# A change to a kernel

A Trainium2 kernel in raw Bass. Each change is traced through the code before it is run; then its result is given, and at the end why.

## The inputs

From the reference program:

~~~python
kernel_name = 'mk_adaln_d1_jaxref_r4_7f7c75'
~~~

The reference program's inputs, by name, type and shape:

~~~text
L0_attn_x: float32 [2, 1024, 512]
L0_attn_Wk: float32 [64, 512]
L0_attn_Wv: float32 [64, 512]
L0_attn_Wo: float32 [512, 64]
L0_attn_Wts: float32 [512, 512]
L0_attn_gate: float32 [512]
L0_attn_time_decay: float32 [64]
L0_attn_time_first: float32 [64]
L0_attn_ln_w: float32 [512]
L0_attn_ln_b: float32 [512]
L0_ffn_Wr: float32 [512, 32]
L0_ffn_Wg: float32 [32, 512, 352]
L0_ffn_Wu: float32 [32, 512, 352]
L0_ffn_Wd: float32 [32, 352, 512]
L0_ffn_Wsg: float32 [512, 1408]
L0_ffn_Wsu: float32 [512, 1408]
L0_ffn_Wsd: float32 [1408, 512]
L0_ffn_Wse: float32 [512, 1]
L0_c: float32 [2, 512]
L0_wmod: float32 [512, 3072]
~~~

## The kernel

This version passes the check below. Parts that the changes do not touch are left out, as marked.

~~~python
from contextlib import ExitStack
import concourse.bass as bass
from concourse import mybir
F32 = mybir.dt.float32
F32R = mybir.dt.float32r
U32 = mybir.dt.uint32
ALU = mybir.AluOpType
ACT = mybir.ActivationFunctionType
AX = mybir.AxisListType
P = 128
LN_EPS = 1e-5
GATE_FLOOR = 0.25
# ... lines 13 to 17 left out
        self.sem, self.at, self.n = sem, start, 0
    def loop(self, var, per):
        self.start, self.per = self.at + self.n, per
        self.at, self.n = self.start + var * per, 0
    def end(self, times):
        assert self.n == self.per, (self.sem, self.n, self.per)
        self.at, self.n = self.start + self.per * times, 0
# ... lines 25 to 31 left out
def build(nc, x, Wk, Wv, Wo, Wts, gate, time_decay, time_first, ln_w, ln_b,
          Wr, Wg, Wu, Wd, Wsg, Wsu, Wsd, Wse, c_in, wmod, out):
    B, T, H = x.shape
    S = Wk.shape[0]
    E, _, F = Wg.shape
    FS = Wsg.shape[1]
    C = H // P
    NT = B * T // P
    BT = T // P
    HB = BT // 2
    GT = 4
# ... lines 43 to 47 left out
    PARTS = [FS // P - 3 * PC, PC, PC, PC]
# ... lines 49 to 51 left out
    assert (H, S, C, CAP * 2, BT, NP, FS % P, HB, PARTS[0]) == (512, 64, 4, P, 8, 16, 0, GT, 2)
    h2_dram = nc.dram_tensor("h2_rows", (B * T, H), F32, kind="Internal").ap()
    ye_dram = nc.dram_tensor("expert_rows", (E * CAP, H), F32, kind="Internal").ap()
    x_rows = x.rearrange("b (i p) h -> p (b i) h", p=P)
# ... lines 56 to 59 left out
    with ExitStack() as ctx:
        def sb(name, shape, dt=F32, scope=ctx):
            return scope.enter_context(nc.sbuf_tensor(name, shape, dt))
        def sems(names):
            return [ctx.enter_context(nc.semaphore(n)) for n in names.split()]
        xres = sb("xres", [P, NT, H])
# ... lines 66 to 91 left out
        with pa:
            xhat = sb("xhat", [P, BT, H], F32, pa)
# ... lines 94 to 100 left out
            kvW = sb("kvW", [P, C, P], F32, pa)
            kE = sb("kE", [S, GW], F32, pa)
            vV = sb("vV", [S, GW], F32, pa)
            states_all = sb("states", [P, 2, GW], F32, pa)
            woT = sb("woT", [S, B, H], F32, pa)
            cols = sb("cols", [P, 24], F32, pa)
# ... lines 107 to 109 left out
            wcol = sb("wcol", [S, 4], F32, pa)
            kvbias = sb("kvbias", [S, 2], F32, pa)
# ... lines 112 to 115 left out
            mv1 = sb("mv1", [P, BT, 2], F32, pa)
            mvx = sb("mvx", [P, 2, 2], F32, pa)
            mvh = sb("mvh", [P, 2, 2], F32, pa)
            ve = sb("ve", [P, BT], F32, pa)
            vex = sb("vex", [P, 2], F32, pa)
            veh = sb("veh", [P, 2], F32, pa)
            neg_half = sb("neg_half", [P, BT], F32, pa)
            neg_one = sb("neg_one", [P, BT], F32, pa)
            eps = sb("eps", [P, BT], F32, pa)
# ... lines 125 to 127 left out
            neg1 = sb("neg1", [P, BT], F32, pa)
            rs = sb("rs", [P, BT], F32, pa)
            rsx = sb("rsx", [P, 2], F32, pa)
            nbx = sb("nbx", [P, 2], F32, pa)
            nb = sb("nb", [P, BT], F32, pa)
            rsh = sb("rsh", [P, 2], F32, pa)
        stage = [h2T[:, k, :, :] for k in range(3)]
        wtsT = h2T[:, 3, :, :]
        woN = ho[:, 0, 0:C * S].rearrange("p (c s) -> p c s", c=C)
# ... lines 137 to 141 left out
        kvT = mx[:, 2, :].rearrange("p (c m) -> p c m", c=C)
        partial = states_all
        states = states_all[0:S, :, :]
# ... lines 145 to 203 left out
        (rows_zero, const_ok, cols_in, kv_in, wo_in, wr_in, stage_in0, stage_in1, stage_in2,
         col_full, col_ok, exp_ok, silu_c_ok, wts_scaled, kvW_ok, bias_full, kvb_ok,
# ... lines 206 to 208 left out
         vef_ok, vex_ok, veh_ok, rsf_ok, rsx_ok, rsh_ok, dve_self, pool_self) = sems(
             "rows_zero const_ok cols_in kv_in wo_in wr_in stage_in0 stage_in1 stage_in2 "
             "col_full col_ok exp_ok silu_c_ok wts_scaled kvW_ok bias_full kvb_ok "
# ... lines 212 to 214 left out
             "vef_ok vex_ok veh_ok rsf_ok rsx_ok rsh_ok dve_self pool_self")
        (w_in, sg_exp, rb_ok, shift_ok, ex_ok, pos_full, mask_ok, scan_ok, route_ok,
# ... lines 217 to 220 left out
         gu_in, dn_in, y_in0, y_in1, y_in2, y_used, y_first, y_read, y_sum, final_ok, out_done) = sems(
             "w_in sg_exp rb_ok shift_ok ex_ok pos_full mask_ok scan_ok route_ok "
             "picked_ok ids_ok at_ok ones_ok tok_full tab_ok slotw_ok nb_ok nbx_ok nbh_ok hn_ok xrow_ok "
             "whi_ok wlo_ok xhi_ok xlo_ok g_full silu_ok u_full "
             "prod_ok phi_ok plo_ok d_full0 d_full1 d_used0 d_used1 x_acc "
             "xg_in et_full et_taken eg_full esilu_ok eprod_ok ey_full ye_ok ye_sent ye_free "
             "gu_in dn_in y_in0 y_in1 y_in2 y_used y_first y_read y_sum final_ok out_done")
        x_in = [sems(f"x_in{b}{h}")[0] for b in range(B) for h in range(2)]
        stage_in = (stage_in0, stage_in1, stage_in2)
        h2_sent = (h2_sent0, h2_sent1, h2_sent2)
        d_full, d_used, y_in = (d_full0, d_full1), (d_used0, d_used1), (y_in0, y_in1, y_in2)
        GATE, LNW, LNB, CC, TD, TF = 0, 4, 8, 12, 20, 21
        M_CA, M_SA, M_SB, M_CB, M_GA, M_GB = range(6)
        BLOCK = [1, 0, 3, 4, 2, 5]
        STAGE = [1, 2, 1, 2, 0, 1]
        VECTORS = [M_CA, M_SA, "wsa", M_SB, M_CB, M_GA, M_GB]
        MOD_AT, WSA_AT, KVB_AT = 32, 96, 112
# ... lines 238 to 243 stand in the diff
        egB, euB, etB, eyB = bank[0:4]
        T_BANKS = (0, 1, 6)
        t_full = {k: sems(f"t_full{k}")[0] for k in T_BANKS}
        t_taken = {k: sems(f"t_taken{k}")[0] for k in T_BANKS}
        s_bank, s_full, s_taken = bank[2:4], (s_full0, s_full1), (s_taken0, s_taken1)
# ... lines 249 to 257 stand in the diff
                turns.append(("xn", t - 1))
            if t >= 6:
                turns.append(("h2", t - 6))
            if t == 7:
                turns += [("spread", 1, K_A), ("spread", 1, K_B)]
            return turns
        def late(t):
            return {4: [("wo", 0), ("wo", 1), ("spread", 0, K_1CB), ("spread", 0, K_SB)],
                    6: [("spread", 0, K_GB), ("spread", 1, K_GB)],
                    14: [("spread", 1, K_1CB)]}.get(t, [])
        def scan_group(t):
# ... lines 269 to 275 stand in the diff
                LATE_TURN = len(TURNS)
            TURNS += before_mixer(t) + amid(t) + late(t)
            PRODUCTS += [("mixer", t)] if t < NT else []
            PRODUCTS += [("project", t - 5)] if 0 <= t - 5 < NT else []
            PRODUCTS += [("kv", scan_group(t))] if scan_group(t) is not None else []
            PRODUCTS += [("router", router_group(t))] if router_group(t) is not None else []
        turn_at, turns_in = {}, dict.fromkeys(T_BANKS, 0)
        for q, t in enumerate(TURNS):
# ... lines 284 to 289 left out
        def turn_taken(eng, t):
            k, n = turn_at[t]
            eng.wait_ge(t_taken[k], n + 1)
# ... lines 293 to 305 left out
        def source(t):
            return FIRST[t % BT]
        def rows_ready(eng, b, i):
            eng.wait_ge((xhat_ok, xrow_ok)[b], ROWS[b].index(i) + 1)
        def xslot(b, s):
            return s if b == 0 else FIRST.index(s)
# ... lines 312 to 332 left out
        def load_shared(sp, p, parts=range(3)):
            lo, n = P * sum(PARTS[:p]), PARTS[p]
            for w in parts:
                if w < 2:
                    sp.dma_start(wguN[:, w, :, 0:n * P], (wsg_v, wsu_v)[w][:, :, lo:lo + n * P]).then_inc(w_in, 16)
                else:
                    sp.dma_start(wdN[:, 0:n, :], Wsd[lo:lo + n * P, :].rearrange("(f p) h -> p f h", p=P)).then_inc(w_in, 16)
        with nc.Block() as block:
            @block.sync
            def _(sp):
                sp.wait_ge(rows_zero, 1)
                for src, r in ((gate, GATE), (ln_w, LNW), (ln_b, LNB)):
                    sp.dma_start(rows[r:r + C, :], src.rearrange("(c p) -> c p", p=P)).then_inc(cols_in, 16)
                sp.dma_start(rows[CC:CC + B * C, :], c_in.rearrange("b (c p) -> (b c) p", p=P)).then_inc(cols_in, 16)
                for src, r in ((time_decay, TD), (time_first, TF)):
# ... lines 348 to 362 stand in the diff
                    sp.wait_ge(part_full, VECTORS.index(j - 2) + 1)
                    load_mod(j)
                turn_full(sp, ("wts", C - 1))
                load_mod(4)
                sp.wait_ge(part_full, VECTORS.index(M_SB) + 1)
                load_mod(5)
                load_x(1, 1)
                load_x(1, 0)
# ... lines 371 to 384 left out
                def load_gate_up(j):
                    for e in range(2):
                        for w, src in enumerate((Wg, Wu)):
# ... lines 388 to 416 left out
                for g in range(NG):
                    for m in range(GT):
# ... lines 419 to 423 left out
                        sp.dma_start(out_rows[:, i, :], xres[:, i, :]).then_inc(out_done, 16)
                sp.wait_ge(out_done, 16 * NT)
            @block.gpsimd
            def _(pool):
# ... lines 428 to 437 left out
                own.tick(3)
                pool.wait_ge(pool_self, own.tick())
                gp.affine_select(out=ident[:, :], in_=ident[:, :], compare_op=ALU.not_equal, fill=1.0,
# ... lines 441 to 448 stand in the diff
                    at = slice(t % 2, t % 2 + 1)
                    gp.tensor_tensor(rsx[:, at], vex[:, at], neg_half[:, 0:1], ALU.pow).then_inc(rsx_ok, 1)
                def out_rstd(t):
# ... lines 452 to 454 left out
                    at = slice(t % 2, t % 2 + 1)
                    gp.tensor_tensor(rsh[:, at], veh[:, at], neg_half[:, 0:1], ALU.pow).then_inc(rsh_ok, 1)
                def mix_rows(t):
                    b, i = divmod(t, BT)
# ... lines 459 to 461 left out
                    elif t == 2:
                        pool.wait_ge(kvW_ok, C)
                        pool.wait_ge(bias_full, 1)
                    elif t == 1:
                        turn_full(pool, ("kv",))
                    if i == 0:
                        turn_taken(pool, ("spread", b, K_A))
                    rows_ready(pool, b, i)
                    gp.tensor_tensor(r, xhat[:, xslot(b, i), :], bc[:, PLACE[K_A], :], ALU.mult).then_inc(pool_self, 1)
                    if i == 0:
                        turn_taken(pool, ("spread", b, K_B))
                    pool.wait_ge(pool_self, own.tick())
                    gp.tensor_tensor(r, r, bc[:, PLACE[K_B], :], ALU.add).then_inc(mix_ok, 1)
                def h2_rows(t):
                    b, i = divmod(t, BT)
                    pool.wait_ge(ho_ok, t + 1)
# ... lines 478 to 485 stand in the diff
                        mixed_rstd(t)
                    if 0 <= t - 5 < NT:
                        out_rstd(t - 5)
                    if t + 1 < NT:
                        mix_rows(t + 1)
# ... lines 491 to 499 stand in the diff
                link(gp.iota(iota_i[:, :], [[1, E]], base=0, channel_multiplier=0))
                link(gp.tensor_copy(iota_e[:, :], iota_i[:, :]))
                link(gp.iota(tok_id[:, :], [[P, NT]], base=0, channel_multiplier=1))
# ... lines 503 to 524 left out
                def close(i):
                    pool.wait_ge(y_sum, i + 1)
                    gp.tensor_tensor(xres[:, i, :], xres[:, i, :], acc[i % NACC][:, :], ALU.add).then_inc(y_used, 1)
# ... lines 528 to 540 left out
            def _(act):
# ... lines 542 to 544 left out
                def take(t):
# ... lines 546 to 550 left out
                    if kind == "wts":
                        a.activation(wtsT[:, t[1], :], src[:, :], ACT.Copy).then_inc(t_taken[k], 1)
                    elif kind == "kv":
                        a.activation(kvT, wide, ACT.Copy).then_inc(t_taken[k], 1)
                    elif kind == "wo":
                        a.activation(woT[:, t[1], :], src[0:S, :], ACT.Copy).then_inc(t_taken[k], 1)
                    elif kind == "spread":
# ... lines 558 to 560 left out
                        else:
                            dst = bc[:, PLACE[what], :]
                            if b and what in (K_A, K_B):
                                act.wait_ge(mix_ok, b * BT)
                            elif b and what == K_1CB:
                                act.wait_ge(ho_ok, b * BT)
                            elif b:
                                act.wait_ge(h2_ok, b * BT)
                        a.activation(dst, src[:, :], ACT.Copy).then_inc(t_taken[k], 1)
                    elif kind == "h":
# ... lines 571 to 573 left out
                        a.activation(hT[:, n % 2, 0, :, :], wide, ACT.Copy).then_inc(hi_ok, 1)
                    elif kind == "xn":
                        g, i = divmod(t[1], GT)
                        if g and i == 0:
                            product_full(act, ("kv", g - 1))
                        a.activation(xnT[:, :, i * P:(i + 1) * P], wide, ACT.Copy).then_inc(t_taken[k], 1)
                    else:
# ... lines 581 to 586 left out
                        b = t[1] // BT
                        for c in range(C):
                            ins = a.activation(h2T[:, g, c, i * P:(i + 1) * P], src[:, c * P:(c + 1) * P], ACT.Identity,
                                               scale=dcol[:, b, K_1CB, c:c + 1], bias=dcol[:, b, K_SB, c:c + 1])
                        ins.then_inc(t_taken[k], 1)
                def next_rows(i):
                    act.wait_ge(nb_ok, 1 if i >= HB else 2)
                    s = xslot(1, i)
                    act.wait_ge(mix_ok, s + 1)
                    turn_full(act, ("h", FIRST.index(s)))
                    a.activation(xhat[:, s, :], xres[:, BT + i, :], ACT.Identity, scale=rs[:, i:i + 1], bias=nb[:, i:i + 1]).then_inc(xrow_ok, 1)
                def norm_mixed(t):
                    r, at = mx[:, t % 3, :], slice(t % 2, t % 2 + 1)
                    act.wait_ge(rsx_ok, t + 1)
                    act.wait_ge(vex_ok, 2 * t + 2)
                    a.activation(nbx[:, at], negx[:, at], ACT.Copy, scale=rsx[:, at]).then_inc(nbx_ok, 1)
                    act.wait_ge(nbx_ok, t + 1)
                    a.activation(r, r, ACT.Identity, scale=rsx[:, at], bias=nbx[:, at]).then_inc(xn_ok, 1)
                def norm_out(t):
                    at = slice(t % 2, t % 2 + 1)
                    act.wait_ge(rsh_ok, t + 1)
                    act.wait_ge(veh_ok, 2 * t + 2)
                    a.activation(nbh[:, at], negh[:, at], ACT.Copy, scale=rsh[:, at]).then_inc(nbh_ok, 1)
# ... lines 610 to 617 left out
                    act.wait_ge(nbh_ok, t + 1)
                    a.activation(ho[:, t % 3, :], xres[:, t, :], ACT.Identity, scale=rsh[:, at], bias=nbh[:, at]).then_inc(hn_ok, 1)
                def part_out(n):
                    act.wait_ge(part_full, n + 1)
# ... lines 622 to 632 stand in the diff
                    product_full(act, ("kv", g))
                    if g:
                        act.wait_ge(st_ok, g)
                    a.activation(kE[:, :], s_bank[k][0:S, :], ACT.Tanh, scale=0.5, bias=kvbias[:, 0:1]).then_inc(e_tanh, 1)
                    a.activation(vV[:, :], s_bank[k][S:2 * S, :], ACT.Identity, bias=kvbias[:, 1:2]).then_inc(s_taken[k], 1)
                    act.wait_ge(e_tanh, g + 1)
                    a.activation(kE[:, :], kE[:, :], ACT.Exp, scale=wcol[:, 2:3], bias=wcol[:, 2:3]).then_inc(e_fac, 1)
                def logits_out(g):
                    k, _ = product_at(("router", g))
                    product_full(act, ("router", g))
                    a.activation(logits[:, g * GT:(g + 1) * GT, :].rearrange("p i r -> p (i r)"),
                                 s_bank[k][:, 0:GT * R], ACT.Copy).then_inc(s_taken[k], 1)
                def sigma_exp(g):
                    product_taken(act, ("router", g))
                    at = slice(g * GT, (g + 1) * GT)
                    a.activation(sigma[:, at], logits[:, at, E], ACT.Exp, scale=-1.0).then_inc(sg_exp, 1)
                def exps(g):
                    act.wait_ge(shift_ok, g + 1)
                    at = slice(g * GT, (g + 1) * GT)
                    a.activation(probs[:, at, :], probs[:, at, :], ACT.Exp).then_inc(ex_ok, 1)
                def split_first(f):
                    if f == 0:
                        act.wait_ge(w_in, 48)
                    if f < NC0:
                        a.activation(wguH[f][:, :, :, :], wgu0[:, :, :, f * P:(f + 1) * P], ACT.Copy).then_inc(whi_ok, 1)
                        return
                    for q in range(NC0):
                        ins = a.activation(wdH[q][:, :], wd0[:, q, :], ACT.Copy)
                    ins.then_inc(whi_ok, 1)
                def split_weights(p, f):
# ... lines 663 to 665 left out
                    a.activation(wguH[f][:, :, :, :], wguN[:, :, :, f * P:(f + 1) * P], ACT.Copy).then_inc(whi_ok, 1)
                def split_down(p):
                    for q in range(2):
                        act.wait_ge(d_full[q], p * NG * GT // 2)
                    for f in range(PARTS[p]):
                        ins = a.activation(wdH[f][:, :], wdN[:, f, :], ACT.Copy)
                    ins.then_inc(whi_ok, 1)
                def split_group(p, g):
                    act.wait_ge(u_full, chunk(p, g, 0) + 1)
                    if p == 0:
                        turn_taken(act, ("h2", g * GT + GT - 1))
                        act.wait_ge(wlo_ok, splits(1, 0))
                    for c in range(C):
                        a.activation(xsH[:, c, :], h2T[:, g, c, :], ACT.Copy).then_inc(xhi_ok, 1)
# ... lines 680 to 686 left out
                def prod_hi(p, g, f):
# ... lines 688 to 690 left out
                    a.activation(prodH[f][:, :], src[:, :], ACT.Copy).then_inc(phi_ok, 1)
                def pair_rows(j):
                    act.wait_ge(et_full, 2 * j + 1)
                    a.activation(xeT[:, :, :], etB[:, :].rearrange("p (c m) -> p c m", c=C), ACT.Copy).then_inc(et_taken, 1)
# ... lines 695 to 699 left out
                def pair_turned(j):
                    act.wait_ge(et_full, 2 * j + 2)
                    for c, (lo, n) in enumerate(FC):
                        ins = a.activation(epT[0:n, c, :], etB[0:n, c * P:(c + 1) * P], ACT.Copy)
                    ins.then_inc(et_taken, 1)
                def pair_out(j):
                    act.wait_ge(ey_full, j + 1)
                    act.wait_ge(ye_free, j + 1)
                    a.activation(ye[:, :], eyB[:, :], ACT.Copy).then_inc(ye_ok, 1)
                def combine_front(g, m):
# ... lines 710 to 713 left out
                    a.activation(acc[i % NACC][:, :], yg[i % NY][:, 0, :], ACT.Copy, scale=slotw[:, i, 0:1]).then_inc(y_first, 1)
# ... lines 715 to 722 left out
                                pair_out(j)
                            if j + 1 < NP:
                                pair_rows(j + 1)
                act.wait_ge(col_ok, 1)
# ... lines 727 to 745 stand in the diff
                    for q in before_mixer(t):
                        take(q)
                    if g >= 0 and s == 0:
                        split_group(0, g)
                    if g >= 0 and s in (1, 2):
# ... lines 751 to 760 stand in the diff
                        norm_mixed(t)
                    if t == BT - 1:
                        scale_weights(1)
                    if 0 <= t - 5 < NT:
# ... lines 765 to 767 left out
                    for k in {5: (0,), 6: (1,), 7: (2, 3), 8: (4, 5), 9: (6,), 10: (7,)}.get(t, ()):
                        next_rows(ROWS[1][k])
                    if scan_group(t) is not None:
                        decay_factor(scan_group(t))
                    for q in late(t):
                        take(q)
# ... lines 774 to 778 left out
                for u, (p, g) in enumerate(UNITS):
# ... lines 780 to 804 left out
            def _(dve):
                v = nc.vector
                own = Tally(dve_self)
                dve.sem_inc(silu_ok, 1)
                dve.sem_inc(plo_ok, 1)
                dve.sem_inc(x_acc, 2)
                def link(ins):
# ... lines 812 to 831 stand in the diff
                    dve.wait_ge(hi_ok, n + 1)
                    v.tensor_tensor(hT[:, n % 2, 1, :, :], bank[k][:, :].rearrange("p (c m) -> p c m", c=C),
                                    hT[:, n % 2, 0, :, :].bitcast(F32), ALU.subtract).then_inc(t_taken[k], 1)
                def scale_weights(b):
                    for c in range(C):
                        dve.wait_ge(wts_hi, b * C + c + 1)
                        v.scalar_tensor_tensor(wtsL[:, c, :], wtsT[:, c, :], dcol[:, b, K_1CA, c:c + 1],
                                               wtsH[:, c, :].bitcast(F32), ALU.mult, ALU.subtract).then_inc(wts_lo, 1)
                dk = lambda kind: dcol[:, :, kind, :].rearrange("p b c -> p c b")
                g1 = gcol[:, 1, :].rearrange("p (c a) -> p c a", a=1).to_broadcast([P, C, B])
                modp = lambda j, n: modb[:, MOD_AT + j * C * B:MOD_AT + (j + n) * C * B]
# ... lines 843 to 848 left out
                v.tensor_copy(cols[:, :], modb[:, 0:24]).then_inc(col_ok, 1)
# ... lines 850 to 854 left out
                link(v.tensor_scalar(gcol[:, 1, :], ecol[:, 0:C], -1.0, 1.0, ALU.mult, ALU.add))
                link(v.tensor_scalar(wcol[:, 2:3], wcol[:, 1:2], -0.5, None, ALU.mult))
                v.tensor_tensor(cT[:, :, 0:B], cols[:, CC:CC + B * C].rearrange("p (b c) -> p c b", b=B),
                                ecol[:, C:C + B * C].rearrange("p (b c) -> p c b", b=B), ALU.mult).then_inc(silu_c_ok, 1)
# ... lines 859 to 867 stand in the diff
                v.tensor_scalar(dk(K_1CA), modc[:, M_CA, :, :], 1.0, None, ALU.add).then_inc(sa_ok, 1)
# ... lines 869 to 888 stand in the diff
                    link(v.tensor_scalar(tmpc[:, 0, :, :], modc[:, src, :, :], 0.0, 2.0, ALU.is_ge, ALU.mult))
                    link(v.tensor_scalar(tmpc[:, 1, :, :], tmpc[:, 0, :, :], -1.0, None, ALU.add))
                    link(v.tensor_scalar(tmpc[:, 2, :, :], modc[:, src, :, :], -1.0, GATE_FLOOR, ALU.mult, ALU.max))
                    link(v.tensor_tensor(tmpc[:, 2, :, :], tmpc[:, 2, :, :], modc[:, src, :, :], ALU.max))
                    return v.tensor_tensor(dk(kind), tmpc[:, 1, :, :], tmpc[:, 2, :, :], ALU.mult)
                def derive_gb():
# ... lines 895 to 907 left out
                def mix_front(t):
# ... lines 909 to 918 left out
                    at = slice(t % 2, t % 2 + 1)
                    v.tensor_tensor(negx[:, at], mvx[:, t % 2, 0:1], neg_one[:, 0:1], ALU.mult).then_inc(vex_ok, 1)
                    v.tensor_tensor(vex[:, at], mvx[:, t % 2, 1:2], eps[:, 0:1], ALU.add).then_inc(vex_ok, 1)
                def residual_sum(t):
                    k, _ = product_at(("project", t))
                    product_full(dve, ("project", t))
                    v.tensor_tensor(xres[:, t, :], s_bank[k][:, :], xres[:, t, :], ALU.add).then_inc(s_taken[k], 1)
                    product_taken(dve, ("project", t))
                    link(v.bn_stats(st6[:, :], xres[:, t, :]))
# ... lines 928 to 930 left out
                    at = slice(t % 2, t % 2 + 1)
                    v.tensor_tensor(negh[:, at], mvh[:, t % 2, 0:1], neg_one[:, 0:1], ALU.mult).then_inc(veh_ok, 1)
                    v.tensor_tensor(veh[:, at], mvh[:, t % 2, 1:2], eps[:, 0:1], ALU.add).then_inc(veh_ok, 1)
                def scale_rows(t):
                    if t % BT == 0:
                        turn_taken(dve, ("spread", t // BT, K_1CB))
                    turn_full(dve, ("h2", t))
                    v.tensor_tensor(ho[:, t % 3, :], ho[:, t % 3, :], bc[:, PLACE[K_1CB], :], ALU.mult).then_inc(ho_ok, 1)
                def kv_scan(g):
                    dve.wait_ge(e_fac, g + 1)
                    product_taken(dve, ("kv", g))
# ... lines 942 to 944 left out
                    v.tensor_tensor_scan(states[:, g % 2, :], wcol[:, 0:1].to_broadcast([S, GW]), kE[:, :],
# ... lines 946 to 965 left out
                def lo_group(p, g, chunks=range(C)):
                    for c in chunks:
# ... lines 968 to 978 left out
                def down(p, g, m):
                    n, i = tile(p, g, m), g * GT + m
                    dve.wait_ge(d_full[m % 2], n // 2 + 1)
                    if p == len(PARTS) - 1:
# ... lines 983 to 987 left out
                        v.tensor_tensor(acc[i % NACC][:, :], acc[i % NACC][:, :], gate_b[:, i // BT, :], ALU.mult).then_inc(y_sum, 1)
                        if g == NG - 1:
                            dve.wait_ge(y_sum, i + 1)
                            v.tensor_tensor(xres[:, i, :], xres[:, i, :], acc[i % NACC][:, :], ALU.add).then_inc(final_ok, 1)
# ... lines 992 to 994 left out
                    v.scalar_tensor_tensor(y[:, :], dB[m % 2][:, :], sigma[:, i:i + 1], gate_b[:, i // BT, :],
                                           ALU.mult, ALU.mult).then_inc(d_used[m % 2], 1)
                    dve.wait_ge(d_used[m % 2], n // 2 + 2)
                    v.tensor_tensor(xres[:, i, :], xres[:, i, :], y[:, :], ALU.add).then_inc(x_acc, 1)
                def sigma_of(g):
                    at = slice(g * GT, (g + 1) * GT)
# ... lines 1001 to 1005 left out
                def shifted_logits(g):
                    at = slice(g * GT, (g + 1) * GT)
# ... lines 1008 to 1010 left out
                def top_experts(g):
                    at, tiles = slice(g * GT, (g + 1) * GT), range(g * GT, (g + 1) * GT)
# ... lines 1013 to 1097 left out
                for t in range(STEPS):
                    g, s = divmod(t - FFN_FROM, GT)
                    if 1 < t + 1 < NT:
                        h_lo(t + 1)
# ... lines 1102 to 1114 left out
                        next_shift(1)
                    if t == 7:
                        next_shift(0)
                    if t < NT:
                        mix_front(t)
                    if 0 <= t - 5 < NT:
                        residual_sum(t - 5)
                    if t == BT - 1:
                        scale_weights(1)
                    if t >= 7:
                        scale_rows(t - 7)
                    if g >= 0 and s == 3:
                        top_experts(g)
                    if t == 8:
# ... lines 1129 to 1131 left out
                        first_lo(NC0)
                    if t == 4:
                        derive()
                    if 3 <= t <= 6:
# ... lines 1136 to 1144 stand in the diff
                        derive_gb()
                scale_rows(NT - 1)
                down(0, EARLY - 1, 2)
                lo_group(0, EARLY)
# ... lines 1149 to 1154 left out
                for u, (p, g) in enumerate(UNITS):
# ... lines 1156 to 1194 left out
                    if ahead:
                        lo_group(*UNITS[u + 1], chunks=range(0, C // 2))
# ... lines 1197 to 1206 left out
                    if ahead:
                        lo_group(*UNITS[u + 1], chunks=range(C // 2, C))
# ... lines 1209 to 1215 left out
            def _(pe):
                mm = nc.tensor
# ... lines 1218 to 1221 left out
                mm.transpose(modb[:, 0:24], rows, ident[0:24, 0:24]).then_inc(col_full, 1)
                def turn(t):
                    kind = t[0]
                    k, n = turn_at[t]
                    if n:
                        pe.wait_ge(t_taken[k], n)
                    dst = bank[k]
                    if kind == "spread":
                        if t[2] in (K_A, K_B):
                            pe.wait_ge(spread_ok, 1)
                        else:
                            pe.wait_ge(mod_ok, 2 if t[2] == K_GB else 1)
                        for c in range(C):
                            ins = mm.matmul(dst[:, c * P:(c + 1) * P], dcol[:, t[1], t[2], c:c + 1].to_broadcast([P, P]),
                                            ident[:, :], start=True, stop=True)
                        ins.then_inc(t_full[k], 1)
                        return
                    if kind == "wts":
                        pe.wait_ge(wts_scaled, C)
                        src = [stage[0][:, c, t[1] * P:(t[1] + 1) * P] for c in range(C)]
                    elif kind == "wo":
                        pe.wait_ge(wo_scaled, (t[1] + 1) * C)
                        src, dst = [woS[:, c, t[1], :] for c in range(C)], dst[0:S, :]
                    else:
                        if kind == "kv":
                            pe.wait_ge(kv_in, 32)
                            r = kvN
                        elif kind == "h":
                            b, i = t[1] // BT, source(t[1])
                            rows_ready(pe, b, i)
                            r = xhat[:, xslot(b, i), :]
                        elif kind == "xn":
                            pe.wait_ge(xn_ok, t[1] + 1)
                            r = mx[:, t[1] % 3, :]
                        else:
                            pe.wait_ge(hn_ok, t[1] + 1)
                            r = ho[:, t[1] % 3, :]
                        src = [r[:, c * P:(c + 1) * P] for c in range(C)]
                    for c in range(C):
                        ins = mm.transpose(dst[:, c * P:(c + 1) * P], src[c], ident[:, :])
                    ins.then_inc(t_full[k], 1)
                def vector_product(n):
                    j = VECTORS[n]
                    if n == 0:
                        pe.wait_ge(silu_c_ok, 1)
                    if n > 1:
                        pe.wait_ge(part_ok, n - 1)
                    if j == "wsa":
                        pe.wait_ge(sa_ok, 1)
                        for q in range(C):
                            turn_taken(pe, ("wts", q))
                        vec, mat = saT, wtsT
                    else:
                        uses = [k for k in range(j + 1) if STAGE[k] == STAGE[j]]
                        pe.wait_ge(stage_in[STAGE[j]], 16 * (len(uses) + (STAGE[j] == 0)))
                        vec, mat = cT, stage[STAGE[j]]
                    for k in range(C):
                        ins = mm.matmul(partb[n % 2][k * Q:(k + 1) * Q, :], vec[:, k, :], mat[:, k, :], start=True, stop=True)
                    ins.then_inc(part_full, 1)
                def vector_columns(n):
# ... lines 1282 to 1286 left out
                    if n == 3:
                        pe.wait_ge(kvb_ok, 1)
                    for cc in range(C):
                        at = (WSA_AT if j == "wsa" else MOD_AT + j * C * B) + cc * B
                        ins = mm.matmul(modb[:, at:at + B], partial[:, n % 2, cc * P:(cc + 1) * P], pick[:, :], start=True, stop=True)
# ... lines 1292 to 1297 left out
                def mixer(t):
                    k = product_bank(("mixer", t))
                    turn_taken(pe, ("h", t))
                    hi, lo, n = hT[:, t % 2, 0, :, :], hT[:, t % 2, 1, :, :], 0
                    for c in range(C):
                        if t % BT == 0:
                            pe.wait_ge(wts_lo, t // BT * C + c + 1)
                        for l, r in ((hi, wtsH), (hi, wtsL), (lo, wtsH)):
                            ins = mm.matmul(s_bank[k][:, :], l[:, c, :], r[:, c, :], start=(n == 0), stop=(n == 3 * C - 1))
                            n += 1
                    ins.then_inc(s_full[k], 1)
                def keys_values(g):
                    k = product_bank(("kv", g))
                    for i in range(GT):
                        turn_taken(pe, ("xn", g * GT + i))
                    if g == 0:
                        pe.wait_ge(kvW_ok, C)
                    for c in range(C):
                        ins = mm.matmul(s_bank[k][:, :], kvW[:, c, :], xnT[:, c, :], start=(c == 0), stop=(c == C - 1))
                    ins.then_inc(s_full[k], 1)
                def project(t):
# ... lines 1319 to 1321 left out
                    if t % BT == 0:
                        turn_taken(pe, ("wo", t // BT))
                    mm.matmul(s_bank[k][:, :], states[:, g % 2, i * P:(i + 1) * P], woT[:, t // BT, :],
                              start=True, stop=True).then_inc(s_full[k], 1)
                def router(g, tiles):
# ... lines 1327 to 1330 left out
                    for i in tiles:
                        turn_taken(pe, ("h2", g * GT + i))
                        for c in range(C):
                            ins = mm.matmul(s_bank[k][:, i * R:(i + 1) * R], h2T[:, g, c, i * P:(i + 1) * P], wrN[:, c, :],
# ... lines 1335 to 1337 left out
                def half(p, g, f, w):
# ... lines 1339 to 1342 left out
                    for c in range(C):
# ... lines 1344 to 1347 left out
                        for l, r in ((wguH, xsH), (wguL, xsH), (wguH, xsL)):
                            ins = mm.matmul(bk[:, :], l[f][:, w, c, :], r[:, c, :], start=(k == 0), stop=(k == 3 * C - 1))
                            k += 1
                    ins.then_inc(full, 1)
                def down_chunks(p, g, m, fs):
                    n, nf = tile(p, g, m), PARTS[p]
                    for f in fs:
# ... lines 1355 to 1358 left out
                        for k, (l, r) in enumerate(((prodH, wdH), (prodH, wdL), (prodL, wdH))):
                            ins = mm.matmul(dB[m % 2][:, :], l[f][:, m * P:(m + 1) * P], r[f][:, :],
# ... lines 1361 to 1380 left out
                def pair_rows(j):
# ... lines 1382 to 1385 left out
                    for c in range(C):
                        ins = mm.transpose(etB[:, c * P:(c + 1) * P], rows_v[:, c, :], ident[:, :])
                    ins.then_inc(et_full, 1)
                def pair_gate_up(j):
# ... lines 1390 to 1393 left out
                    for c in range(C):
                        for w, bk in enumerate((egB, euB)):
                            for e in range(2):
                                side = slice(e * CAP, (e + 1) * CAP)
                                ins = mm.matmul(bk[side, 0:F], xeT[:, c, side], egu[:, e, w, c, :], start=(c == 0), stop=(c == C - 1))
                    ins.then_inc(eg_full, 1)
                def pair_turned(j):
                    pe.wait_ge(eprod_ok, j + 1)
                    for c, (lo, n) in enumerate(FC):
                        ins = mm.transpose(etB[0:n, c * P:(c + 1) * P], eprod[:, lo:lo + n], ident[:, :])
                    ins.then_inc(et_full, 1)
                def pair_down(j):
# ... lines 1406 to 1409 left out
                    for c, (lo, n) in enumerate(FC):
                        for e in range(2):
                            side = slice(e * CAP, (e + 1) * CAP)
                            ins = mm.matmul(eyB[side, :], epT[0:n, c, side], ed[0:n, e, c, :], start=(c == 0), stop=(c == len(FC) - 1))
# ... lines 1414 to 1425 left out
                def positions():
# ... lines 1427 to 1432 left out
                    mm.matmul(counts, tri[:, :], mask.rearrange("p e i -> p i e"), start=True, stop=False)
                    mm.matmul(counts, ones[:, :], upto.rearrange("p e i -> p i e"), start=False, stop=True).then_inc(pos_full, 1)
                def slot_tokens(s):
# ... lines 1436 to 1439 left out
                    n = GT * TOP_K
                    for k in range(k0, k0 + 8):
                        ins = mm.matmul(tokB, at_slot[q % 3][:, k, :], ids[:, q * n + k, :],
# ... lines 1443 to 1464 stand in the diff
                    for q in before_mixer(t):
                        turn(q)
                    if t < NT:
# ... lines 1468 to 1479 stand in the diff
                        router(r, [0, 1])
                    if t < GT:
                        vector_columns(t + 3)
                    if g >= 0:
                        early_piece(g, 2 * s + 1)
                    for q in late(t):
                        turn(q)
                    if r is not None:
                        router(r, [2, 3])
                for u, (p, g) in enumerate(UNITS):
# ... lines 1490 to 1518 left out
def kernel(**inputs):
# ... lines 1520 to 1529 left out
    for i, (shape, dtype) in enumerate(_OUTS):
# ... lines 1531 to 1536 left out
~~~

## The check

Each version is built for the chip and then run in the instruction-level simulator with its race detector on. The run must end, and the outputs must be finite and agree with the reference within bounds. A version can fail by a data race, a semaphore race, a deadlock, NaN or inf, wrong values, a read of memory that it has not written, or a refusal by the build. The simulator fills memory that was never written with NaN and refuses most reads of bytes that still belong to an earlier tile.

## Change 1, to the kernel above

~~~diff
--- before.py
+++ after.py
@@ -238,6 +238,7 @@
         K_1CA, K_A, K_B, K_1CB, K_SB, K_GB, K_GA = range(7)
         PLACE = {K_A: 0, K_B: 1, K_1CB: 2, K_SB: 3}
         FIRST = [(i + HB) % BT for i in range(BT)]
+        FIRST_PARTS = [slice(HB, HB + 1), slice(HB + 1, BT), slice(0, HB), slice(HB, BT), slice(0, HB)]
         ROWS = [FIRST, [FIRST[k] for k in (0, 1, 4, 2, 5, 3, 6, 7)]]
         modb, partb = bank[4], (bank[5], bank[7])
         gB, uB, dB = bank[4], bank[5], bank[6:8]
@@ -249,9 +250,9 @@
         STEPS = NT + 6
         FFN_FROM = 10
         def before_mixer(t):
-            return [("h", t + 1)] if t + 1 < NT else []
+            return [("h", t + 1)] if 0 < t and t + 1 < NT else []
         def amid(t):
-            turns = [("spread", 0, K_A), ("spread", 0, K_B)] if t == 0 else []
+            turns = [("h", 1), ("spread", 0, K_A), ("spread", 0, K_B), ("kv",)] if t == 0 else []
             if t == 15:
                 turns.append(("spread", 1, K_SB))
             if 0 < t <= NT:
@@ -269,7 +270,7 @@
             return t // GT - 1 if t % GT == 0 and 0 < t <= NT else None
         def router_group(t):
             return (t - 9) // GT if t % GT == 1 and t >= 9 else None
-        TURNS = [("wts", q) for q in range(C)] + [("kv",), ("h", 0)]
+        TURNS = [("wts", q) for q in range(C)] + [("h", 0)]
         PRODUCTS, LATE_TURN = [], None
         for t in range(STEPS):
             if t == FFN_FROM:
@@ -348,15 +349,16 @@
                     sp.dma_start(rows[r:r + 1, 0:S], src.rearrange("(a s) -> a s", a=1)).then_inc(cols_in, 16)
                 def load_mod(j):
                     sp.dma_start(stage[STAGE[j]], wmod_v[:, :, BLOCK[j] * 512:(BLOCK[j] + 1) * 512]).then_inc(stage_in[STAGE[j]], 16)
-                def load_x(b, h):
-                    lo = b * BT + h * HB
-                    sp.dma_start(xres[:, lo:lo + HB, :], x_rows[:, lo:lo + HB, :]).then_inc(x_in[b * 2 + h], 16)
+                def load_x(b, h, first=0):
+                    lo, hi = b * BT + h * HB + first, b * BT + (h + 1) * HB
+                    sp.dma_start(xres[:, lo:hi, :], x_rows[:, lo:hi, :]).then_inc(x_in[b * 2 + h], 16)
+                sp.dma_start(stage[0], Wts.rearrange("(c p) d -> p c d", p=P)).then_inc(stage_in0, 16)
+                sp.dma_start(xres[:, HB, :], x_rows[:, HB, :]).then_inc(x_in[1], 16)
                 load_mod(0)
                 load_mod(1)
-                sp.dma_start(stage[0], Wts.rearrange("(c p) d -> p c d", p=P)).then_inc(stage_in0, 16)
+                load_x(0, 1, 1)
                 sp.dma_start(kvN[0:S, :], Wk).then_inc(kv_in, 16)
                 sp.dma_start(kvN[S:2 * S, :], Wv).then_inc(kv_in, 16)
-                load_x(0, 1)
                 load_x(0, 0)
                 sp.dma_start(woN, Wo.rearrange("(c p) s -> p c s", p=P)).then_inc(wo_in, 16)
                 for j in (2, 3):
@@ -441,8 +443,7 @@
                                  base=0, pattern=[[-1, P]], channel_multiplier=1).then_inc(const_ok, 1)
                 def first_rstd(n):
                     pool.wait_ge(vef_ok, n + 1)
-                    h = 1 - n % 2
-                    at = slice(h * HB, (h + 1) * HB)
+                    at = FIRST_PARTS[n]
                     gp.tensor_tensor(rs[:, at], ve[:, at], neg_half[:, at], ALU.pow).then_inc(rsf_ok, 1)
                 def mixed_rstd(t):
                     pool.wait_ge(vex_ok, 2 * t + 2)
@@ -478,8 +479,8 @@
                     if i == 0:
                         turn_taken(pool, ("spread", b, K_SB))
                     gp.tensor_tensor(ho[:, t % 3, :], ho[:, t % 3, :], bc[:, PLACE[K_SB], :], ALU.add).then_inc(h2_ok, 1)
-                first_rstd(0)
-                first_rstd(1)
+                for n in range(3):
+                    first_rstd(n)
                 mix_rows(0)
                 for t in range(STEPS):
                     if t < NT:
@@ -491,9 +492,9 @@
                     if t >= 7:
                         h2_rows(t - 7)
                     if t == 4:
-                        first_rstd(2)
+                        first_rstd(3)
                     if t == 6:
-                        first_rstd(3)
+                        first_rstd(4)
                 h2_rows(NT - 1)
                 mixer_over(pool)
                 link(gp.memset(ones[:, :], 1.0))
@@ -622,11 +623,11 @@
                     if n > 1:
                         act.wait_ge(part_used, n - 1)
                     a.activation(partial[:, n % 2, :], partb[n % 2][:, :], ACT.Copy).then_inc(part_ok, 1)
-                def scale_weights(b):
+                def scale_weights(b, chunks=range(C)):
                     if b:
                         product_full(act, ("mixer", b * BT - 1))
                     act.wait_ge(sa_ok, 1)
-                    for c in range(C):
+                    for c in chunks:
                         a.activation(wtsH[:, c, :], wtsT[:, c, :], ACT.Copy, scale=dcol[:, b, K_1CA, c:c + 1]).then_inc(wts_hi, 1)
                 def decay_factor(g):
                     k, _ = product_at(("kv", g))
@@ -727,19 +728,16 @@
                 a.activation(ecol[:, 0:C], cols[:, GATE:GATE + C], ACT.Exp, scale=-1.0).then_inc(exp_ok, 1)
                 a.activation(ecol[:, C:C + B * C], cols[:, CC:CC + B * C], ACT.Exp, scale=-1.0).then_inc(exp_ok, 1)
                 a.activation(wcol[:, 0:2], cols[0:S, TD:TD + 2], ACT.Exp).then_inc(exp_ok, 1)
+                for q in range(C):
+                    take(("wts", q))
+                take(("h", 0))
                 part_out(0)
                 part_out(1)
                 for q in range(C):
-                    take(("wts", q))
-                take(("kv",))
+                    turn_taken(act, ("wts", q))
+                scale_weights(0, [0])
                 part_out(2)
-                for q in range(C):
-                    turn_taken(act, ("wts", q))
-                scale_weights(0)
-                take(("h", 0))
-                turn_taken(act, ("kv",))
-                for c in range(C):
-                    a.activation(kvW[:, c, :], kvT[:, c, :], ACT.Copy, scale=cols[:, LNW + c:LNW + c + 1]).then_inc(kvW_ok, 1)
+                scale_weights(0, [1, 2, 3])
                 act.wait_ge(kvb_ok, 1)
                 for t in range(STEPS):
                     g, s = divmod(t - FFN_FROM, GT)
@@ -751,10 +749,18 @@
                         prod_hi(0, g, s - 1)
                     if g >= 0 and s < 2:
                         gate_only(0, g, s)
+                    for q in amid(t) if t == 0 else []:
+                        take(q)
                     if t < GT:
                         part_out(t + 3)
-                    for q in amid(t):
+                    for q in amid(t) if t else []:
                         take(q)
+                    if t == 0:
+                        turn_taken(act, ("kv",))
+                        for c in range(C):
+                            a.activation(kvW[:, c, :], kvT[:, c, :], ACT.Copy, scale=cols[:, LNW + c:LNW + c + 1]).then_inc(kvW_ok, 1)
+                    if t == 4:
+                        act.wait_ge(kvb_ok, 1)
                     if g >= 0 and s == 2:
                         exps(g)
                     if t < NT:
@@ -812,20 +818,20 @@
                     ins.then_inc(dve_self, 1)
                     dve.wait_ge(dve_self, own.tick())
                 def first_stats(b, i):
-                    dve.wait_ge(x_in[b * 2 + i // HB], 16)
+                    dve.wait_ge(x_in[b * 2 + i // HB], 32 if b == 0 and i > HB else 16)
                     link(v.bn_stats(st6[:, :], xres[:, b * BT + i, :]))
                     link(v.bn_aggr(mv1[:, i, :], st6[:, :]))
-                def first_var(h):
-                    at = slice(h * HB, (h + 1) * HB)
+                def first_var(n):
+                    at = FIRST_PARTS[n]
                     v.tensor_tensor(ve[:, at], mv1[:, at, 1], eps[:, at], ALU.add).then_inc(vef_ok, 1)
                 def first_rows(i):
-                    dve.wait_ge(rsf_ok, 1 if i >= HB else 2)
+                    dve.wait_ge(rsf_ok, 1 if i == HB else 2 if i > HB else 3)
                     v.tensor_scalar(xhat[:, i, :], xres[:, i, :], mv1[:, i, 0:1], rs[:, i:i + 1],
                                     ALU.subtract, ALU.mult).then_inc(xhat_ok, 1)
                 def next_shift(h):
                     at = slice(h * HB, (h + 1) * HB)
                     link(v.tensor_tensor(neg1[:, at], mv1[:, at, 0], neg_one[:, at], ALU.mult))
-                    dve.wait_ge(rsf_ok, 4 - h)
+                    dve.wait_ge(rsf_ok, 5 - h)
                     v.tensor_tensor(nb[:, at], neg1[:, at], rs[:, at], ALU.mult).then_inc(nb_ok, 1)
                 def h_lo(n):
                     k, _ = turn_at[("h", n)]
@@ -859,9 +865,10 @@
                 dve.wait_ge(stage_in0, 16)
                 for c in range(C):
                     v.tensor_scalar(stage[0][:, c, :], stage[0][:, c, :], gcol[:, 0, c:c + 1], None, ALU.mult).then_inc(wts_scaled, 1)
-                for i in FIRST[0:HB]:
-                    first_stats(0, i)
-                first_var(1)
+                first_stats(0, HB)
+                first_var(0)
+                first_rows(HB)
+                h_lo(0)
                 used(dve, M_SA)
                 link(v.tensor_copy(modc[:, 0:2, :, :].rearrange("p j c b -> p (j c b)"), modp(0, 2)))
                 link(v.tensor_copy(saT[:, :, 0:B], modc[:, M_SA, :, :]))
@@ -869,20 +876,22 @@
                 dve.wait_ge(sa_ok, 1)
                 link(v.tensor_tensor(dk(K_A), dk(K_1CA), g1, ALU.mult))
                 link(v.tensor_tensor(tmpc[:, 0, :, :], modc[:, M_SA, :, :], g1, ALU.mult))
-                for i in FIRST[0:HB]:
-                    first_rows(i)
                 scale_weights(0)
-                h_lo(0)
-                dve.wait_ge(bias_full, 1)
                 used(dve, "wsa")
                 v.tensor_tensor(dk(K_B), modb[:, WSA_AT:WSA_AT + C * B].rearrange("p (c b) -> p c b", c=C),
                                 tmpc[:, 0, :, :], ALU.add).then_inc(spread_ok, 1)
+                for i in FIRST[1:HB]:
+                    first_stats(0, i)
+                first_var(1)
+                for i in FIRST[1:HB]:
+                    first_rows(i)
+                h_lo(1)
+                dve.wait_ge(bias_full, 1)
                 link(v.tensor_scalar(kvbias[:, 0:1], modb[0:S, KVB_AT:KVB_AT + 1], 0.5, None, ALU.mult))
                 v.tensor_copy(kvbias[:, 1:2], modb[0:S, KVB_AT + 1:KVB_AT + 2]).then_inc(kvb_ok, 1)
                 for i in FIRST[HB:BT]:
                     first_stats(0, i)
-                first_var(0)
-                h_lo(1)
+                first_var(2)
                 for i in FIRST[HB:BT]:
                     first_rows(i)
                 def floored(src, kind):
@@ -1136,9 +1145,9 @@
                         for q in FIRST[2 * (t - 3):2 * (t - 3) + 2]:
                             first_stats(1, q)
                     if t == 4:
-                        first_var(1)
+                        first_var(3)
                     if t == 6:
-                        first_var(0)
+                        first_var(4)
                     if scan_group(t) is not None:
                         kv_scan(scan_group(t))
                     if t == 4:
@@ -1443,22 +1452,15 @@
                                         start=(s == 0 and k == 0), stop=(q == NG - 1 and k == n - 1))
                     if s % 2:
                         ins.then_inc(tok_full, 1)
+                for q in range(C):
+                    turn(("wts", q))
+                turn(("h", 0))
                 vector_product(0)
                 vector_product(1)
                 vector_columns(0)
                 vector_columns(1)
-                for q in range(C):
-                    turn(("wts", q))
-                turn(("kv",))
                 vector_product(2)
-                turn_taken(pe, ("kv",))
-                for w in range(2):
-                    for c in range(C):
-                        ins = mm.matmul(modb[0:S, KVB_AT + w:KVB_AT + w + 1], kvT[:, c, w * S:(w + 1) * S], cols[:, LNB + c:LNB + c + 1],
-                                        start=(c == 0), stop=(c == C - 1))
-                ins.then_inc(bias_full, 1)
                 vector_columns(2)
-                turn(("h", 0))
                 for t in range(STEPS):
                     g, s = divmod(t - FFN_FROM, GT)
                     r = router_group(t)
@@ -1468,12 +1470,20 @@
                         mixer(t)
                     if 0 <= t - 5 < NT:
                         project(t - 5)
-                    if t < GT:
+                    if 0 < t < GT:
                         vector_product(t + 3)
                     if g >= 0:
                         early_piece(g, 2 * s)
                     for q in amid(t):
                         turn(q)
+                    if t == 0:
+                        vector_product(3)
+                        turn_taken(pe, ("kv",))
+                        for w in range(2):
+                            for c in range(C):
+                                ins = mm.matmul(modb[0:S, KVB_AT + w:KVB_AT + w + 1], kvT[:, c, w * S:(w + 1) * S], cols[:, LNB + c:LNB + c + 1],
+                                                start=(c == 0), stop=(c == C - 1))
+                        ins.then_inc(bias_full, 1)
                     if scan_group(t) is not None:
                         keys_values(scan_group(t))
                     if r is not None:
~~~

### Trace

1. The hunks, in order.
- `FIRST_PARTS`: column slices [4:5], [5:8], [0:4], [4:8], [0:4] of `rs`, `ve`, `mv1`.
- `before_mixer(0)` is now empty. `amid(0)` gains `("h", 1)` and `("kv",)`, and `("kv",)` leaves the head of `TURNS`. This touches `turn_at`, `t_full`, `t_taken`.
- SP: tile 4 of `xres` gets its own DMA on `x_in[1]`, tiles 5 to 7 a second DMA on the same semaphore. `Wts` is loaded first.
- Pool: `first_rstd` runs 5 times and takes `FIRST_PARTS[n]` (`vef_ok`, `rsf_ok`).
- ACT: `scale_weights` takes chunks. The prologue is reordered and keeps `act.wait_ge(kvb_ok, 1)` as a context line. The `kvW` copies move into trip t == 0, and a second `kvb_ok` wait appears at t == 4.
- DVE: new thresholds on `x_in` and `rsf_ok`. `h_lo(0)` comes earlier. The `bias_full` wait moves behind `h_lo(1)`. `first_var` is renumbered.
- PE: the `wts` turns and `("h", 0)` come first. The bias matmuls into `modb` (bank 4) and `bias_full` move into trip t == 0, after the `amid(0)` turns.

2. PE prologue. The four `wts` turns wait on `wts_scaled` >= 4, which DVE gives after `stage_in0` >= 16. ACT takes each of them in the same order. `turn(("h", 0))` has `source(0)` = `FIRST[0]` = 4 and `rows_ready` waits for `xhat_ok` >= 1. DVE gives that through `first_stats(0, 4)`, `first_var(0)` (`vef_ok` = 1), Pool `first_rstd(0)` (`rsf_ok` = 1) and `first_rows(4)`, which waits for `rsf_ok` >= 1. ACT takes `("h", 0)` and raises `hi_ok` to 1, and `h_lo(0)` runs. None of these needs a `vector_product`, so moving them to the front closes no cycle.

3. Rest of the prologue. `vector_product(0)` and `(1)` wait on `silu_c_ok` and on `stage_in[1]`, `stage_in[2]` >= 16. ACT `part_out(0)`, `part_out(1)` follow its `("h", 0)` take. `vector_product(2)` waits on `part_ok` >= 1, `sa_ok` >= 1 and the four `wts` takes. ACT runs `scale_weights(0, [0])` after `sa_ok`, then `part_out(2)`, then chunks 1 to 3, so `wts_hi` reaches 4. DVE `scale_weights(0)` waits for `wts_hi` 1 to 4 and then calls `used(dve, "wsa")`. The body of `used` is left out. `part_out(2)` stands before ACT chunks 1 to 3, and PE's `vector_columns(2)` does not wait on `wts_lo` in the printed lines. All engines can reach this point.

4. The line after the ACT prologue. The hunk ends with `scale_weights(0, [1, 2, 3])`, then the unchanged `act.wait_ge(kvb_ok, 1)`, then `for t in range(STEPS):`. ACT therefore issues nothing of trip 0 until `kvb_ok` is 1. Can `kvb_ok` be raised while ACT stands there?

5. Who raises `kvb_ok`. The printed increment is DVE's `v.tensor_copy(kvbias[:, 1:2], modb[0:S, KVB_AT + 1:KVB_AT + 2]).then_inc(kvb_ok, 1)`. In the new order it stands behind two waits on the DVE stream: `h_lo(1)` and `dve.wait_ge(bias_full, 1)`.

6. First path, `h_lo(1)`. It holds `dve.wait_ge(hi_ok, n + 1)`, so `hi_ok` >= 2. The printed increment of `hi_ok` is the ACT copy into `hT[:, n % 2, 0, :, :]` in `take` for kind "h". The prologue takes only `("h", 0)`, giving `hi_ok` = 1. `("h", 1)` is now in `amid(0)`, taken at `for q in amid(t) if t == 0 else []: take(q)`, inside trip 0. In the passing version `h_lo(1)` stood after the `kvb_ok` increment, so this dependence is new. DVE waits for `hi_ok` = 2, ACT waits for `kvb_ok` = 1, and each count lies behind the other's wait.

7. Second path, `bias_full`. PE raises it at t == 0 after `turn_taken(pe, ("kv",))`, which is `eng.wait_ge(t_taken[k], n + 1)`. For the `kv` turn that count comes from `a.activation(kvT, wide, ACT.Copy).then_inc(t_taken[k], 1)`, on ACT, again in `amid(0)`. In the passing version `take(("kv",))` was in the ACT prologue, ahead of the `kvb_ok` wait. Now the chain runs: ACT `kvb_ok` wait, DVE `kvbias` copy, `bias_full`, PE `turn_taken(("kv",))`, ACT `take(("kv",))`, which is behind the first wait. This is a second cycle, independent of step 6. `kvb_ok` does not appear among the printed start increments of DVE (`silu_ok`, `plo_ok`, `x_acc`). The new wait at t == 4 is never reached.

8. State at the stop. ACT has `hi_ok` = 1, `wts_hi` = 4, `part_ok` = 3 and stands on `kvb_ok`. DVE raises `spread_ok`, runs stats for tiles 5, 6, 7 with `x_in[1]` >= 32, `first_var(1)`, and `first_rows(5..7)` after `rsf_ok` >= 2, then stops in `h_lo(1)`. Pool stands in `first_rstd(2)` on `vef_ok` >= 3, which `first_var(2)` would give after the blocked lines. PE runs `mixer(0)` and the `amid(0)` turns until a bank it needs is not taken, at the latest at `turn_taken(pe, ("kv",))`. No engine can release another.

9. Does `x_in[1]` give a semaphore race before the stop? Two DMAs now add 16 each: tile 4, then tiles 5 to 7 via `load_x(0, 1, 1)`, with no wait on SP between them. `first_stats(0, 4)` waits for 16, since `i > HB` is false at i = 4. The Trainium skill, page "DMA: Bandwidth & Descriptors", states that completion is not FIFO per issuing engine and that with two DMAs in flight on one semaphore a wait can pass on the later one's increments. So the value 16 can be met without tile 4 having landed. This is a true fault, and the wait executes before the cycle of steps 6 and 7 closes. It needs the larger, later DMA, issued behind two `load_mod` transfers, to count before the small first one is complete, so it is possible and not certain. The waits for 32 cover both DMAs.

10. Remaining counts. `vef_ok` runs 1 to 5 over `first_var(0..4)` and `first_rstd(n)` waits for n + 1. `first_rows` thresholds 1, 2, 3 match slices [4:5], [5:8], [0:4]. `next_shift(1)` waits for 4 (slice [4:8]) and `next_shift(0)` for 5 (slice [0:4]), matching `FIRST_PARTS[3]` and `[4]`. `xhat_ok` still follows `FIRST`. `kvW_ok` still totals 4. No allocation grows, and the moved instructions keep their engines.

11. Weighing. The cycle through `act.wait_ge(kvb_ok, 1)` is made wholly of printed lines, closes by two separate paths, and holds on every schedule. The shared `x_in[1]` wait for 16 comes earlier in time and could be reported first as a semaphore race, but whether it shows depends on the timing of the two DMAs, so it ranks second. The version is expected to fail by a deadlock, with ACT on `kvb_ok` and DVE on `hi_ok`.

Verdict before the run: it deadlocks (chance of passing: 2 in 100).

### Result

The version failed with a semaphore race.

~~~text
SemaphoreRace: DVE (I-2112) waits for semaphore $211 x_in01 >= 16, which can be met by SP (I-60) (incremented it to 16) and also by SP (I-63) (incremented it to 32): on hardware the wait may pass after either.
~~~

## Trying a fix

Step 9 found it: DVE (I-2112) is the wait for `x_in01` ($211) >= 16 in `first_stats(0, 4)`; SP (I-60) loads tile 4, SP (I-63) tiles 5 to 7. Tile 4 needs its own semaphore. Steps 4 to 7's early `kvb_ok` wait must also go.

~~~diff
--- before.py
+++ after.py
@@ -227,4 +227,5 @@
              "gu_in dn_in y_in0 y_in1 y_in2 y_used y_first y_read y_sum final_ok out_done")
         x_in = [sems(f"x_in{b}{h}")[0] for b in range(B) for h in range(2)]
+        x_first = sems("x_first")[0]
         stage_in = (stage_in0, stage_in1, stage_in2)
         h2_sent = (h2_sent0, h2_sent1, h2_sent2)
@@ -354,5 +355,5 @@
                     sp.dma_start(xres[:, lo:hi, :], x_rows[:, lo:hi, :]).then_inc(x_in[b * 2 + h], 16)
                 sp.dma_start(stage[0], Wts.rearrange("(c p) d -> p c d", p=P)).then_inc(stage_in0, 16)
-                sp.dma_start(xres[:, HB, :], x_rows[:, HB, :]).then_inc(x_in[1], 16)
+                sp.dma_start(xres[:, HB, :], x_rows[:, HB, :]).then_inc(x_first, 16)
                 load_mod(0)
                 load_mod(1)
@@ -739,5 +740,4 @@
                 part_out(2)
                 scale_weights(0, [1, 2, 3])
-                act.wait_ge(kvb_ok, 1)
                 for t in range(STEPS):
                     g, s = divmod(t - FFN_FROM, GT)
@@ -819,5 +819,5 @@
                     dve.wait_ge(dve_self, own.tick())
                 def first_stats(b, i):
-                    dve.wait_ge(x_in[b * 2 + i // HB], 32 if b == 0 and i > HB else 16)
+                    dve.wait_ge(x_first if b == 0 and i == HB else x_in[b * 2 + i // HB], 16)
                     link(v.bn_stats(st6[:, :], xres[:, b * BT + i, :]))
                     link(v.bn_aggr(mv1[:, i, :], st6[:, :]))
~~~

Each first-batch wait now counts one DMA, so no later load can meet it. Without the early `kvb_ok` wait, ACT can take `("h", 1)` and `("kv",)`; the wait at t == 4 still precedes `decay_factor(0)`, the reader of `kvbias`. One more semaphore is used, and left-out bank assignments or waits could hide another fault. The printed order of the four engines supports a pass. Chance of passing: 83 in 100.

The patched version passed the check.

The pass confirms the two repairs together: a semaphore of its own for tile 4, and no `kvb_ok` wait ahead of the ACT loop. Neither was run alone, so the deadlock of steps 4 to 7 stays a reading of the code; the patched version was not run on a chip. The patch cures the fault, adds no wait and keeps the early tile 4 load, for one more semaphore.

## Why change 1 failed

The rule: for a wait for at least a count, an increment that it did not count is safe when it is ordered after the wait, or after the increments that it counted. The second load's increment is ordered after neither, since SP has no wait between the two loads. The message shows that the simulated order did not excuse this. Before the change each `x_in` semaphore carried one DMA, so 16 had one source.

A chip could be harmed too (not run). The Trainium skill, "DMA: Bandwidth & Descriptors", states that each DMA engine that takes part in a transfer posts its own increment, so a later DMA's early completions can fill the count. `bn_stats` could then read partitions of tile 4 that have not landed.

The trace in hindsight. Step 9 found the fault and discounted it: "so it is possible and not certain". Step 11 repeated this: "whether it shows depends on the timing of the two DMAs, so it ranks second". That holds for harm on a chip, but the check concerns ordering: the message reports a wait that "can be met by" one increment "and also by" another, although the first came first in the simulated run.

That condition can be read from the printed code whatever the timing. Step 9 also placed this wait correctly before the cycle, since `first_stats(0, HB)` precedes `h_lo(1)` on DVE. It should have ranked first, and the verdict should have named the race in place of the deadlock.

Steps 4 to 7 hold as a reading of the code, and the patched version drops the wait they name. No run shows the deadlock itself, because the first run stopped at the race and the second had both repairs.

To carry over. When a change puts two DMAs on one semaphore, check every wait below the full total that is not already met by increments its engine is ordered after: if the increment that the wait does not count is ordered neither after the wait nor after the increment that it counts, the wait can be met by either and the checker reports it whatever the timing. Rank such a wait above a deadlock that lies later in the same engine's stream.
